# A change to a kernel

A Trainium2 kernel in raw Bass. Each change is traced through the code before it is run; then its result is given, and at the end why.

## The inputs

From the reference program:

~~~python
kernel_name = 'mk_seq_postln_d2_jaxref_r8_54e96c'
~~~

The reference program's inputs, by name, type and shape:

~~~text
L0_attn_x: float32 [2, 512, 512]
L0_attn_Wq_down: float32 [512, 64]
L0_attn_Wq_up: float32 [64, 512]
L0_attn_Wq_rope: float32 [512, 8192]
L0_attn_Wkv_down: float32 [512, 64]
L0_attn_Wk_up: float32 [64, 512]
L0_attn_Wv_up: float32 [64, 512]
L0_attn_Wk_rope: float32 [512, 64]
L0_attn_Wo: float32 [512, 512]
L0_ffn_w1: float32 [1376, 512]
L0_ffn_w3: float32 [1376, 512]
L0_ffn_w2: float32 [512, 1376]
L0_ffn_lora_A1: float32 [16, 512]
L0_ffn_lora_B1: float32 [1376, 16]
L0_ffn_lora_A3: float32 [16, 512]
L0_ffn_lora_B3: float32 [1376, 16]
L0_ffn_lora_A2: float32 [16, 1376]
L0_ffn_lora_B2: float32 [512, 16]
L1_attn_Wq: float32 [512, 4096]
L1_attn_Wk: float32 [512, 1024]
L1_attn_Wv: float32 [512, 1024]
L1_attn_Wo: float32 [4096, 512]
L1_ffn_weight: float32 [512, 512]
L1_ffn_bias: float32 [512]
L1_ffn_centroids: float32 [64, 512]
L1_ffn_assignments: int32 [512]
~~~

## The kernel

This version passes the check below. Parts that the changes do not touch are left out, as marked.

~~~python
import math
from contextlib import ExitStack
import concourse.bass as bass
from concourse import mybir
F32 = mybir.dt.float32
F32R = mybir.dt.float32r
ACT = mybir.ActivationFunctionType
ALU = mybir.AluOpType
AXX = mybir.AxisListType.X
P = 128
T = 1024
NB = 2
S = T // NB
D = 512
DC = D // P
TT = T // P
ST = S // P
# ... lines 18 to 20 left out
ROPE = 64
GH = 4
# ... lines 23 to 32 left out
def mla_stage(nc, ctx, dram, sb, groups=NG):
    SCALE = float((HD0 + ROPE) ** -0.5)
    own = ExitStack()
    with own:
        def buf(name, shape, dt=F32):
            return own.enter_context(nc.sbuf_tensor(name, shape, dt))
        def sem(name):
            return ctx.enter_context(nc.semaphore(name))
# ... lines 41 to 48 left out
        probs = buf("probs", [P, GH, ST, S])
# ... lines 50 to 58 left out
        V_slot, V_parts, V, O, ident = sb["V_slot"], sb["V_parts"], sb["V"], sb["X"], sb["ident"]
        ps_score = [own.enter_context(nc.psum_tensor(f"ps_score{i}", [P, 2, S], F32)) for i in range(2)]
        ps_max = [own.enter_context(nc.psum_tensor(f"ps_max{i}", [P, S], F32)) for i in range(2)]
        ps_x = own.enter_context(nc.psum_tensor("ps_x", [P, S], F32))
        ps_o = own.enter_context(nc.psum_tensor("ps_o", [P, S], F32))
        w_in = sem("wq_in")
        w_step = sem("wq_step")
        w_split = sem("wq_split")
# ... lines 67 to 84 left out
        o_taken = sem("o_taken")
# ... lines 86 to 102 left out
        gate_sp, gate_pool = sb["gate_sp"], sb["gate_pool"]
# ... lines 104 to 109 left out
        def bank(n):
# ... lines 111 to 116 left out
        hi = {"q": sb["X"][:, :, :].bitcast(F32R).rearrange("p t n -> p (t n)").rearrange("p (m t) -> p m t", m=DC),
              "k": halves[:, 0, :, :]}
        lo = {"q": Q1[:, :, :, :].rearrange("p b j s -> p (b j s)").rearrange("p (m t) -> p m t", m=DC),
# ... lines 120 to 216 left out
        def _(pool):
# ... lines 218 to 227 left out
            def values(g, b, n, first):
# ... lines 229 to 234 left out
                def part(slot, k):
# ... lines 236 to 289 left out
        def _(act):
            def high(n, b, pair, src=ps_x):
                act.wait_ge(q_made, 2 * n + pair + 1)
                for k in range(2):
                    ins = act.activation(Q2[0:ROPE, b, 2 * pair + k, :], src[k * ROPE:(k + 1) * ROPE, :], ACT.Copy)
# ... lines 295 to 364 left out
        def _(dve):
            def low(n, b, pair, src=ps_x):
                dve.wait_ge(q_high, 2 * n + pair + 1)
                for k in range(2):
                    ins = dve.tensor_tensor(Q1[ROPE:P, b, 2 * pair + k, :], src[k * ROPE:(k + 1) * ROPE, :],
# ... lines 370 to 375 left out
            def normalise(g, b, n):
                dve.wait_ge(o_turned, n + 1)
                outs = ps_x[:, :].rearrange("p (u m) -> p u m", u=ST * GH)
                dve.reciprocal(recip[:, :, :, :].rearrange("p t h a -> p (t h) a"), outs[:, :, VP * HD0:VP * HD0 + 1])\
                   .then_inc(r_made, 1)
                dve.tensor_reduce(o_sum[:, :, :, :].rearrange("p t h d -> p (t h) d"),
                                  outs[:, :, 0:VP * HD0].rearrange("p u (d k) -> p u d k", k=VP), axis=AXX, op=ALU.add)\
                   .then_inc(r_made, 1)
                dve.wait_ge(r_made, 2 * n + 2)
                dve.tensor_tensor(O[:, b * ST:(b + 1) * ST, bass.ds(g * GH * HD0, GH * HD0)].rearrange(
                    "p t (h d) -> p t h d", h=GH), o_sum[:, :, :, :],
                    recip[:, :, :, :].broadcast_to([P, ST, GH, HD0]), ALU.mult).then_inc(o_made, 1)
# ... lines 388 to 403 left out
            for n in range(NB, N_R):
                kind, m, b = jobs[n]
                dve.wait_ge(job_high, n + 1)
                dve.tensor_tensor(lo[kind][:, m, b * S:(b + 1) * S], bank(n), hi[kind][:, m, b * S:(b + 1) * S],
                                  ALU.subtract).then_inc(job_low, 1)
# ... lines 409 to 435 left out
        def _(pe):
# ... lines 437 to 471 left out
            def outputs(n, b, t):
                if t == V_FIRST:
                    pe.wait_ge(exped, 8 * (n + 1))
                    pe.wait_ge(v_in, 2 * n + 2)
                if t >= PAIRED:
                    for j in range(GH):
                        pe.matmul(ps_o[32 * j:32 * (j + 1), :], V_slot[:, b, t - PAIRED, j, :], probs[:, j, t, :],
                                  start=t == V_FIRST, stop=False)
                    return
                if t == FIRST_PAIRED:
                    pe.wait_ge(p_low, GH * (n + 1))
                for part in (p_hi, p_lo):
                    for j in range(GH):
                        last = pe.matmul(ps_o[32 * j:32 * (j + 1), :], V_parts[:, b, t, j, :], part[:, j, t, :],
                                         start=False, stop=t == V_LAST and part is p_lo)
                if t == V_LAST:
                    last.then_inc(pv_made, 1)
            def turn_o(n):
                pe.wait_ge(o_taken, n + 1)
# ... lines 491 to 552 left out
            def body(g, first, last):
                for b in range(NB):
# ... lines 555 to 557 left out
                    for kind, at in PE_ORDER:
# ... lines 559 to 565 left out
                        if kind == "T":
                            pe.wait_ge(max_taken, 16 * (n + 1))
                            for t in range(ST):
                                ins = pe.transpose(ps_max[0][0:GH, t * P:(t + 1) * P], row_max[:, t, :], ident[:, :])
                            ins.then_inc(max_turned, 1)
# ... lines 571 to 607 left out
GQ = 4
# ... lines 609 to 611 left out
def norm_stage(nc, ctx, name, sb, round, out=None, ahead=None):
    own = ExitStack()
    with own:
        X, ident = sb["X"], sb["ident"]
# ... lines 616 to 620 left out
        turned = [own.enter_context(nc.psum_tensor(f"{name}turned{i}", [P, DC, P], F32)) for i in range(4)]
        eps_set, mean_var, rooted, inverse = (sb["norm_" + s] for s in ("eps_set", "mean_var", "rooted", "inverse"))
# ... lines 623 to 628 left out
        def _(dve):
# ... lines 630 to 633 left out
            dve.reciprocal(dev[:, :], dev[:, :]).then_inc(inverse, 1)
            dve.wait_ge(inverse, TT + round)
            for t in range(TT):
                dve.tensor_scalar(X[:, t, :], X[:, t, :], moments[:, t, 0:1], dev[:, t:t + 1],
                                  ALU.subtract, ALU.mult).then_inc(normed, 1)
            if out is None:
                for t in range(TT):
                    dve.wait_ge(high, base + t + 1)
                    dve.tensor_tensor(sb["xl"][:, :, t * P:(t + 1) * P], turned[t % 4][:, :, :],
                                      sb["xh"][:, :, t * P:(t + 1) * P], ALU.subtract).then_inc(low, 1)
# ... lines 644 to 682 left out
    def buf(name, shape, dt=F32):
        m[name] = own.enter_context(nc.sbuf_tensor("ffn_" + name, shape, dt))
    def sem(name):
        m[name] = ctx.enter_context(nc.semaphore("ffn_" + name))
# ... lines 687 to 711 left out
def swiglu_lora_high(act, m, parts):
    act.wait_ge(m["lora_in"], 64)
    for part in parts:
# ... lines 715 to 717 left out
        act.activation(out, raw, ACT.Copy).then_inc(m["lora_high"], 1)
def swiglu_lora_low(dve, m, part):
    rows = [slice(32 * k, 32 * (k + 1)) for k in range(3)]
    dve.wait_ge(m["lora_high"], part + 1)
# ... lines 722 to 730 left out
    dve.tensor_tensor(out, raw, high, ALU.subtract).then_inc(m["lora_low"], 1)
def swiglu_w_high(act, m, s):
    act.wait_ge(m["raw_in"][s % RAW], 16 * (s // RAW + 1))
    act.activation(m["w_hi"][:, s % RING, :, :, :].rearrange("p i c n -> p (i c n)"), m["raw"][:, s % RAW, 0:W13],
                   ACT.Copy).then_inc(m["w_high"], 1)
# ... lines 736 to 741 left out
def swiglu_stage(nc, ctx, dram, sb, mem):
    own = ExitStack()
    with own:
        def buf(name, shape, dt=F32):
            return own.enter_context(nc.sbuf_tensor("ffn_" + name, shape, dt))
        def sem(name):
            return ctx.enter_context(nc.semaphore("ffn_" + name))
# ... lines 749 to 757 left out
        ident, stats = sb["ident"], sb["stats"]
# ... lines 759 to 781 left out
        taken = sem("taken")
# ... lines 783 to 785 left out
        o_taken = sem("o_taken")
# ... lines 787 to 790 left out
        for s in ("eps_set", "mean_var", "rooted", "inverse", "normed", "x_turned", "high", "low"):
            sb["norm_" + s] = ctx.enter_context(nc.semaphore("norm_" + s))
        eps_set, mean_var, rooted, inverse = (sb["norm_" + s] for s in ("eps_set", "mean_var", "rooted", "inverse"))
# ... lines 794 to 808 left out
        def _(pool):
            def second(s):
                pool.wait_ge(w2_high, s + 1)
                pool.tensor_tensor(w2_lo[:, s % RING, :], raw[:, s % RAW, W13:W13 + D], w2_hi[:, s % RING, :],
                                   ALU.subtract).then_inc(w2_low, 1)
# ... lines 814 to 820 left out
        def _(act):
            def take_o(t):
# ... lines 823 to 825 left out
                act.activation(oT[:, t % 2, :, :].rearrange("p c n -> p (c n)"), o_banks[t % 2][:, :], ACT.Copy)\
                   .then_inc(o_taken, 1)
# ... lines 828 to 830 left out
            def high_x(t):
                act.wait_ge(x_turned, t + 1)
                act.activation(xh[:, :, t * P:(t + 1) * P], x_banks[t % 4][:, :].rearrange("p (c n) -> p c n", c=DC),
                               ACT.Copy).then_inc(x_high, 1)
# ... lines 835 to 851 left out
            for s, (half, m) in enumerate(STEPS):
                if m == 0:
                    act.wait_ge(u_made, half + 1)
                    act.activation(u[:, :], ps_u[0:SLOTS, :], ACT.Copy, scale=LORA_SCALE).then_inc(u_high, 1)
# ... lines 856 to 860 left out
                act.activation(w2_hi[:, s % RING, :], raw[:, s % RAW, W13:W13 + D], ACT.Copy).then_inc(w2_high, 1)
# ... lines 862 to 872 left out
                act.activation(g_hi[:, s % 2, :], g[:, s % 2, :], ACT.Copy).then_inc(g_high, 1)
        @block.vector
        def _(dve):
            def fold(s):
                dve.wait_ge(delta, s + 1)
                dve.wait_ge(raw_in[s % RAW], 16 * (s // RAW + 1))
                dve.scalar_tensor_tensor(out=raw[:, s % RAW, W13:W13 + D], in0=ps_delta[:, :], scalar=LORA_SCALE,
                                         in1=raw[:, s % RAW, W13:W13 + D], op0=ALU.mult, op1=ALU.add).then_inc(folded, 1)
            def low_u(half):
                dve.wait_ge(u_high, half + 1)
                dve.scalar_tensor_tensor(out=u[64:SLOTS, :], in0=ps_u[64:SLOTS, :], scalar=LORA_SCALE,
                                         in1=u[64:SLOTS, :], op0=ALU.mult, op1=ALU.subtract).then_inc(u_low, 1)
            def add_out(half):
                dve.wait_ge(down, HT * (half + 1))
                for t in range(ST):
                    row = X[:, half * ST + t, :]
                    dve.tensor_tensor(row, ps_down[t][:, :], row, ALU.add).then_inc(taken, 1)
            def count_out(half):
                for t in range(ST):
                    dve.wait_ge(taken, half * ST + t + 1)
                    dve.bn_stats(sb["stats"][:, half * ST + t, :], X[:, half * ST + t, :]).then_inc(counted, 1)
            def low_x(t):
                dve.wait_ge(x_high, t + 1)
                dve.tensor_tensor(xl[:, :, t * P:(t + 1) * P], x_banks[t % 4][:, :].rearrange("p (c n) -> p c n", c=DC),
                                  xh[:, :, t * P:(t + 1) * P], ALU.subtract).then_inc(x_low, 1)
            dve.memset(eps[:, :], EPS).then_inc(eps_set, 1)
            for t in range(TT):
# ... lines 900 to 902 left out
                dve.tensor_tensor(X[:, t, :], y_banks[t % 2][:, :], x[:, t, :], ALU.add).then_inc(y_taken, 1)
# ... lines 904 to 910 left out
                dve.reciprocal(dev[:, t:t + 1], dev[:, t:t + 1]).then_inc(inverse, 1)
                dve.wait_ge(inverse, t + 1)
                dve.tensor_scalar(X[:, t, :], X[:, t, :], moments[:, t, 0:1], dev[:, t:t + 1],
                                  ALU.subtract, ALU.mult).then_inc(normed, 1)
                for part in {3: (0, 1), 4: (2,), 5: (3,), 6: (4,)}.get(t, ()):
                    swiglu_lora_low(dve, mem, part)
            for s, (half, m) in enumerate(STEPS):
# ... lines 918 to 925 left out
                if half and m == 1:
                    add_out(0)
# ... lines 928 to 931 left out
                dve.tensor_tensor(g[:, s % 2, :], ps_h[1][:, :], gate[:, :], ALU.mult).then_inc(g_made, 1)
                dve.wait_ge(g_high, s + 1)
                dve.tensor_tensor(g_lo[:, s % 2, :], g[:, s % 2, :], g_hi[:, s % 2, :], ALU.subtract).then_inc(g_low, 1)
                if half and m == 1:
                    count_out(0)
            add_out(1)
# ... lines 938 to 940 left out
        def _(pe):
            TERMS = ((0, 0), (1, 0), (0, 1))
            x = (xh, xl)
            def turn_o(t):
                if t >= 2:
                    pe.wait_ge(o_taken, t - 1)
                for c in range(DC):
                    last = pe.transpose(o_banks[t % 2][:, c * P:(c + 1) * P], X[:, t, c * P:(c + 1) * P], ident[:, :])
                last.then_inc(o_turned, 1)
            def merge(t):
                pe.wait_ge(o_taken, t + 1)
                if t >= 2:
                    pe.wait_ge(y_taken, t - 1)
                for c in range(DC):
                    last = pe.matmul(y_banks[t % 2][:, :], oT[:, t % 2, c, :], wo[:, c, :], start=c == 0, stop=c == DC - 1)
                last.then_inc(y_made, 1)
            def turn_x(t):
# ... lines 958 to 960 left out
                for c in range(DC):
                    last = pe.transpose(x_banks[t % 4][:, c * P:(c + 1) * P], X[:, t, c * P:(c + 1) * P], ident[:, :])
# ... lines 963 to 969 left out
            def low_rank(half):
                a = (mem["a_hi"], mem["a_lo"])
                k = 0
                for i, j in TERMS:
# ... lines 974 to 978 left out
            def project(s, half, m):
                pe.wait_ge(w_low, s + 1)
                w = (w_hi, w_lo)
                for i in range(2):
                    if s:
                        pe.wait_ge((gated, g_made)[i], s)
                    k = 0
                    for part, j in TERMS:
                        for c in range(DC):
                            pe.matmul(ps_h[i][:, :], w[part][:, s % RING, i, c, :], x[j][:, c, half * S:(half + 1) * S],
                                      start=k == 0, stop=False)
                            k += 1
                    if m == i == 0:
                        pe.wait_ge(u_low, half + 1)
                    pe.matmul(ps_h[i][:, :], mem["b"][:, i, m * P:(m + 1) * P], u[:, :], start=False, stop=True)\
                      .then_inc(hidden[i], 1)
            def project_down(s):
# ... lines 996 to 998 left out
                if half and m == 0:
                    pe.wait_ge(taken, ST)
                gs, ws = (g_hi, g_lo), (w2_hi, w2_lo)
                for t in range(ST):
                    for k, (i, j) in enumerate(TERMS):
# ... lines 1004 to 1008 left out
            for t in range(TT):
                if t + 1 < TT:
                    turn_o(t + 1)
                merge(t)
# ... lines 1013 to 1019 left out
            for s, (half, m) in enumerate(STEPS):
# ... lines 1021 to 1028 left out
                project(s, half, m)
# ... lines 1030 to 1032 left out
def gqa_memory(nc, own, ctx):
    m = {}
    for name, shape in (("wq_raw", [P, GQ, DC, P]), ("wkv_raw", [P, 2, DC, P]),
                        ("wo_raw", [P, GQ, D]),
                        ("tables", [P, 4, S])):
# ... lines 1038 to 1049 left out
def gqa_first_loads(sp, dram, m):
    gqa_load_qkv(sp, dram, m, 0)
    sp.dma_start(m["tables"][:, :, :], dram["tables"].rearrange("i p s -> p i s")).then_inc(m["tables_in"], 16)
    gqa_load_wo(sp, dram, m, 0)
def gqa_stage(nc, ctx, dram, sb, mem):
    own = ExitStack()
    with own:
        def buf(name, shape, dt=F32):
            return own.enter_context(nc.sbuf_tensor(name, shape, dt))
        def psum(name, shape):
            return own.enter_context(nc.psum_tensor(name, shape, F32))
        def sem(name):
            return ctx.enter_context(nc.semaphore("gqa_" + name))
        X, xh, xl, ident = sb["X"], sb["xh"], sb["xl"], sb["ident"]
        NU = GQ * NB
        wq_raw, wkv_raw, wo_raw, tables = (mem[name] for name in ("wq_raw", "wkv_raw", "wo_raw", "tables"))
        wq = [buf(f"wq_{k}", [P, GQ, DC, P], F32R) for k in ("hi", "lo")]
        wkv = [buf(f"wkv_{k}", [P, 2, DC, P], F32R) for k in ("hi", "lo")]
# ... lines 1068 to 1078 stand in the diff
        inverse = buf("inverse", [P, ST])
        mask = buf("mask_sb", [P, 2, P], F32R)
        mask_raw = buf("mask_raw", [P, 2, P])
        ps_s = [psum(f"ps_s{i}", [P, S]) for i in range(3)]
        place = {3: (0, 0), 2: (1, 0), 0: (1, 3 * P), 1: (2, 0)}
        ps_t = [psum(f"ps_t{i}", [P, S]) for i in range(2)]
        ps_r = [psum(f"ps_r{i}", [P, S]) for i in range(2)]
        ps_o = psum("ps_o1", [P, S])
        pieces = [[(0, 0)], [(1, 0), (3, 3 * P)], [(2, 0)]]
        tables_in = mem["tables_in"]
        mask_set = sem("mask_set")
        wqkv_in = mem["wqkv_in"]
        wo_in = mem["wo_in"]
        step = sem("step")
        wkv_split = sem("wkv_split")
        wq_split = sem("wq_split")
        wo_split = sem("wo_split")
        made = sem("made")
# ... lines 1097 to 1103 stand in the diff
        scored = sem("scored")
        maxed = sem("maxed")
        exped = sem("exped")
# ... lines 1107 to 1115 stand in the diff
        first_splits = [([w[:, i] for w in parts], raw[:, i], count)
                        for i in range(2) for parts, raw, count in ((wkv, wkv_raw, wkv_split), (wq, wq_raw, wq_split))]
        FIRST = len(first_splits)
        START, PER, TAKEN = 4, 3 * NU - 4, 3 * NU - 6
        def ring_query(u): return u
        def ring_next(k): return NU + k
        def ring_out(last, j): return (NU if last else NU + 4) + j
# ... lines 1123 to 1129 stand in the diff
            with engine.Fori(0, NKV - 1) as kv:
                body(kv, False)
            body(NKV - 1, True)
        @block.sync
        def _(sp):
            def body(kv, last):
                if not last:
                    sp.wait_ge(wkv_split, 2 * (kv + 1))
                    sp.sem_inc(gate_sp, 1)
                    sp.wait_ge(wq_split, GQ * (kv + 1))
                    sp.sem_inc(gate_sp, 1)
                    gqa_load_qkv(sp, dram, mem, kv + 1)
                    sp.wait_ge(wo_split, GQ * (kv + 1))
                    sp.sem_inc(gate_sp, 1)
# ... lines 1144 to 1146 left out
        def _(pool):
# ... lines 1148 to 1155 left out
            def split(parts, raw, count, at_step):
                pool.sem_inc(gate_pool, 1)
                hi, lo = parts
                pool.tensor_copy(hi, raw).then_inc(step, 1)
                pool.wait_ge(step, at_step)
                pool.tensor_tensor(lo, raw, hi, ALU.subtract).then_inc(count, 1)
            EACH = 2 + 2 * GQ
            def split_kv(i, at_step):
                split([w[:, i, :, :] for w in wkv], wkv_raw[:, i, :, :], wkv_split, at_step)
            def split_q(h, at_step):
# ... lines 1166 to 1195 stand in the diff
                        pool.wait_ge(made, START + PER * kv)
                    if u == 3 and not last:
                        pool.wait_ge(wqkv_in, 32 * (kv + 2))
                    kind, h = after[u]
                    if kind == "o" or not last:
                        n += 1
                        {"o": split_o, "kv": split_kv, "q": split_q}[kind](h, s + n)
# ... lines 1203 to 1256 stand in the diff
            run(act, body)
        @block.vector
# ... lines 1259 to 1276 stand in the diff
                        dve.wait_ge(scored, i + 1)
                    bank, at = place[t]
                    dve.tensor_reduce(minus_max[:, t:t + 1], ps_s[bank][:, at:at + (t + 1) * P], axis=AXX, op=ALU.max,
                                      negate=True).then_inc(maxed, 1)
            def normalise(i, u):
                dve.wait_ge(exped, ONE + ST * (i + 1))
                dve.reciprocal(inverse[:, :], sums[:, u % 2, :]).then_inc(inverted, 1)
# ... lines 1284 to 1297 stand in the diff
            dve.wait_ge(tables_in, 16)
            for n in range(START):
                rope(n, n, n % 2, 1 - n % 2, n, n % 2, n == 0, n == 1)
            def body(kv, last):
                r = START + RP * kv
                ring = START + PER * kv
                tk = START + TAKEN * kv
                i = NU * kv
                def add_out(j):
                    at = ring_out(last, j)
                    dve.wait_ge(made, ring + at + 1)
                    dve.tensor_tensor(X[:, j, :], ps_r[(START + at) % 2][:, :], X[:, j, :], ALU.add).then_inc(taken, 1)
                    if last:
                        dve.wait_ge(taken, tk + take_out(last, j) + 1)
# ... lines 1312 to 1333 stand in the diff
        @block.tensor
        def _(pe):
            TERMS = ((0, 0), (1, 0), (0, 1))
            x = (xh, xl)
            def project(w, sl, b, bank):
                k = 0
                for i, j in TERMS:
                    for c in range(DC):
                        last = pe.matmul(ps_r[bank][:, :], w[i][:, sl, c, :], x[j][:, c, b * S:(b + 1) * S],
                                         start=k == 0, stop=k == 3 * DC - 1)
                        k += 1
                last.then_inc(made, 1)
# ... lines 1346 to 1352 stand in the diff
                pe.wait_ge(r_low, rope + 1)
                pe.wait_ge(exped, ONE + ST * i)
                for t in (3, 2, 0, 1):
                    bank, at = place[t]
                    n = (t + 1) * P
                    out = ps_s[bank][:, at:at + n]
                    for k, (q, kk) in enumerate(TERMS):
                        pe.matmul(out, Q[q][:, b, t * P:(t + 1) * P], K[kk][:, b, 0:n], start=k == 0, stop=False)
                    last = pe.matmul(ps_s[bank][:, at + n - P:at + n], mask[:, 0, :], mask[:, 1, :],
                                     start=False, stop=True)
                last.then_inc(scored, 1)
# ... lines 1364 to 1391 stand in the diff
                        k += 1
                ins.then_inc(made, 1)
            pe.wait_ge(wkv_split, 1)
            project(wkv, 0, 0, 0)
            pe.wait_ge(wq_split, 1)
            project(wq, 0, 0, 1)
            pe.wait_ge(taken, 1)
            project(wkv, 0, 1, 0)
            pe.wait_ge(taken, 2)
            project(wq, 0, 1, 1)
            pe.wait_ge(mask_set, 4)
            def body(kv, last):
                tk = START + TAKEN * kv
                r = START + RP * kv
                i = NU * kv
                def query(u):
                    pe.wait_ge(wq_split, GQ * kv + u // 2 + 1)
                    if u < 4:
                        pe.wait_ge(v_taken, 2 * kv + u - 1)
                    else:
                        pe.wait_ge(taken, tk + take_query(u) - 1)
                    project(wq, u // 2, u % 2, (START + ring_query(u)) % 2)
                scores(i, 0, r - 3)
                pe.wait_ge(wkv_split, 2 * kv + 2)
                for b in range(NB):
                    pe.wait_ge(taken, tk + b - 1)
                    project(wkv, 1, b, (START + b) % 2)
# ... lines 1419 to 1454 stand in the diff
    for name, shape, dt in (("w_dense", [P, DC, D], F32), ("cent", [P, DC, NCL], F32), ("bias_sb", [1, D], F32),
                            ("assign_i", [NCL, D], mybir.dt.int32)):
        m[name] = own.enter_context(nc.sbuf_tensor(name, shape, dt))
    for name in ("cent_in", "w_in", "small_in"):
        m[name] = ctx.enter_context(nc.semaphore("cl_" + name))
    return m
def cluster_loads(sp, dram, m):
    sp.dma_start(m["cent"][:, :, :], dram["centroids"].rearrange("(c p) n -> p c n", p=P)).then_inc(m["cent_in"], 16)
# ... lines 1463 to 1465 left out
def cluster_stage(nc, ctx, sb, mem):
    own = ExitStack()
    with own:
        def buf(name, shape, dt=F32):
            return own.enter_context(nc.sbuf_tensor(name, shape, dt))
        def sem(name):
            return ctx.enter_context(nc.semaphore("cl_" + name))
        X, xh, xl, ident = sb["X"], sb["xh"], sb["xl"], sb["ident"]
# ... lines 1474 to 1480 left out
        which = buf("which", [NCL, 1])
# ... lines 1482 to 1515 left out
        taken = sem("taken")
# ... lines 1517 to 1525 left out
        def _(act):
            act.wait_ge(w_in, 16)
            act.activation(wh[:, :, :], w[:, :, :], ACT.Copy).then_inc(w_done, 1)
            for b in range(NB):
                act.wait_ge(turnable, b + 1)
                act.activation(logits_T[:, b, :], (ps_c, ps_h)[b][0:NCL, :], ACT.Copy).then_inc(turn_taken, 1)
            act.wait_ge(shifted, 1)
            act.activation(soft[:, :, :], soft[:, :, :], ACT.Exp, scale=1.0 / TEMPERATURE).then_inc(exped, 1)
        @block.vector
        def _(dve):
            n = [0]
            def after(ins):
                n[0] += 1
                ins.then_inc(step, 1)
# ... lines 1540 to 1542 left out
            dve.tensor_tensor(cl[:, :, :], cent[:, :, :], ch[:, :, :], ALU.subtract).then_inc(cent_done, 1)
            dve.wait_ge(w_done, 1)
            dve.tensor_tensor(wl[:, :, :], w[:, :, :], wh[:, :, :], ALU.subtract).then_inc(w_done, 1)
# ... lines 1546 to 1548 left out
            dve.tensor_tensor(bias_l[:, :], bias[:, :], bias_h[:, :], ALU.subtract).then_inc(bias_done, 1)
# ... lines 1550 to 1553 left out
            dve.tensor_tensor(soft[:, :, :], ps_l[:, :, :], top[:, :, :].broadcast_to([P, TT, NCL]),
                              ALU.subtract).then_inc(shifted, 1)
            dve.wait_ge(exped, 1)
            after(dve.tensor_reduce(total[:, :, 0], soft[:, :, :], axis=AXX, op=ALU.add))
            after(dve.reciprocal(total[:, :, 0], total[:, :, 0]))
            after(dve.tensor_tensor(soft[:, :, :], soft[:, :, :], total[:, :, :].broadcast_to([P, TT, NCL]), ALU.mult))
# ... lines 1560 to 1566 left out
            dve.tensor_scalar(onehot[:, :], assign[:, :], which[:, 0:1], chosen[:, 0:1], ALU.is_equal, ALU.mult)\
# ... lines 1568 to 1570 left out
            for t in range(TT):
                dve.wait_ge(made, t + 1)
                dve.scalar_tensor_tensor(out=dense[:, t % 2, :], in0=ps_d[t % 4][:, :], scalar=query[:, t:t + 1],
                                         in1=column[:, :], op0=ALU.mult, op1=ALU.mult).then_inc(taken, 1)
                dve.wait_ge(taken, t + 1)
                dve.tensor_tensor(X[:, t, :], X[:, t, :], dense[:, t % 2, :], ALU.add).then_inc(added, 1)
# ... lines 1577 to 1580 left out
        def _(pe):
            TERMS = ((0, 0), (1, 0), (0, 1))
            x = (xh, xl)
            pe.wait_ge(cent_done, 1)
            for b in range(NB):
                k = 0
                for i, j in TERMS:
# ... lines 1588 to 1592 left out
            for b in range(NB):
                pe.wait_ge(turn_taken, b + 1)
                for t in range(ST):
                    last = pe.transpose(ps_l[:, b * ST + t, :], logits_T[:, b, t * P:(t + 1) * P],
                                        ident[0:NCL, 0:NCL])
# ... lines 1598 to 1600 left out
            def dense_tile(t):
                if t >= 4:
                    pe.wait_ge(taken, t - 3)
# ... lines 1604 to 1621 left out
def program(nc, dram, out):
    for name in ("content_q", "content_k"):
        dram[name] = nc.dram_tensor(name, (NH0, PARTS * HD0, T), F32, kind="Internal").ap()
    with ExitStack() as ctx:
        def keep(stack, name, shape, dt=F32):
            sb[name] = stack.enter_context(nc.sbuf_tensor(name, shape, dt))
        sb = {name: ctx.enter_context(nc.semaphore(name)) for name in ("gate_sp", "gate_pool")}
# ... lines 1629 to 1635 left out
        sb["wo0_in"] = ctx.enter_context(nc.semaphore("wo0_in"))
# ... lines 1637 to 1657 left out
def layouts(i):
# ... lines 1659 to 1676 left out
    sin = np.concatenate([-np.sin(angle), np.sin(angle)], 0).astype(np.float32)
# ... lines 1678 to 1715 left out
~~~

## The check

Each version is built for the chip and then run in the instruction-level simulator with its race detector on. The run must end, and the outputs must be finite and agree with the reference within bounds. A version can fail by a data race, a semaphore race, a deadlock, NaN or inf, wrong values, a read of memory that it has not written, or a refusal by the build. The simulator fills memory that was never written with NaN and refuses most reads of bytes that still belong to an earlier tile. The race detector takes semaphore waits and drains, with what follows from them, as order. Queue order serves between TensorE's matmuls and transposes, except in the row-tile case below; on another engine it does not order a compute instruction's write after an earlier compute instruction's read, whatever the distance. It also counts as data races, when nothing orders them, two engines on one PSUM bank and 32-partition quadrant, reads included; two matmuls from different row tiles of one tiling mode into one bank and quadrant; and two Pool instructions in which different Q7 cores both read or both write the same 16 partitions, the cores being counted from each operand's start partition. A wait on an engine's compute instruction covers its earlier compute instructions. Most reads of SBUF or PSUM bytes last written under another tensor's name are refused, padding included.

## Change 1, to the kernel above

~~~diff
--- before.py
+++ after.py
@@ -1068,11 +1068,15 @@
         wo = [buf(f"wo_{k}", [P, GQ, D], F32R) for k in ("hi", "lo")]
         K = [buf(f"k_{k}", [P, NB, S], F32R) for k in ("hi", "lo")]
         Q = [buf(f"q_{k}", [P, 2, S], F32R) for k in ("hi", "lo")]
-        V = buf("v1", [P, NB, ST, P])
-        by_sin = buf("by_sin", [P, S])
+        V = [buf(f"v_{k}", [P, NB, ST, P], F32R) for k in ("hi", "lo")]
+        by_sin = buf("by_sin", [P, 2, S])
         roped = buf("roped", [P, 2, S])
-        probs = buf("probs1", [P, 2, ST, S])
-        probsT = buf("probsT", [P, 3, S])
+        ROWS = [P * t * (t + 1) // 2 for t in range(ST + 1)]
+        probs = buf("probs1", [P, 2, ROWS[ST]])
+        TURNED = [(0, S), (S, S), (2 * S, 2 * P)]
+        probsT = [buf(f"probsT_{k}", [P, 2 * S + 2 * P], F32R) for k in ("hi", "lo")]
+        values_T = probs[:, 1, 0:NB * S].rearrange("p (b s) -> p b s", b=NB)
+        o_raw = buf("o_raw", [P, 2, S])
         O = [buf(f"o_{k}", [P, NB, GQ, S], F32R) for k in ("hi", "lo")]
         minus_max = buf("minus_max", [P, ST])
         sums = buf("sums", [P, 2, ST])
@@ -1097,7 +1101,8 @@
         taken = sem("taken")
         v_taken = sem("v_taken")
         v_turned = sem("v_turned")
-        v_ready = sem("v_ready")
+        v_high = sem("v_high")
+        v_low = sem("v_low")
         summed = sem("summed")
         r_high = sem("r_high")
         r_low = sem("r_low")
@@ -1107,9 +1112,11 @@
         inverted = sem("inverted")
         normed = sem("normed")
         turned = sem("turned")
-        t_taken = sem("t_taken")
+        t_high = sem("t_high")
+        t_low = sem("t_low")
+        o_step = sem("o_step")
         pv_made = sem("pv_made")
-        o_high = sem("o_high")
+        o_taken = sem("o_taken")
         o_low = sem("o_low")
         counted = sem("counted")
         gate_sp, gate_pool = sb["gate_sp"], sb["gate_pool"]
@@ -1123,7 +1130,7 @@
         def take_query(u): return u - 2
         def take_next(k): return NU - 2 + k
         def take_out(last, j): return (NU - 2 if last else NU + 2) + j
-        ONE = 1
+        ONE, TWO = 1, 2
         RP = NU + 2
         block = own.enter_context(nc.Block())
         def run(engine, body):
@@ -1166,30 +1173,47 @@
                 split([w[:, h, :, :] for w in wq], wq_raw[:, h, :, :], wq_split, at_step)
             def split_o(h, at_step):
                 split([w[:, h, :] for w in wo], wo_raw[:, h, :], wo_split, at_step)
-            def rope(n, at, parts):
+            def rope(n, at, parts, take):
+                pool.wait_ge(taken, take + 1)
+                pool.sem_inc(gate_pool, 1)
+                pool.tensor_tensor(roped[:, at, :], roped[:, at, :], by_sin[:, at, :], ALU.add).then_inc(summed, 1)
                 pool.wait_ge(summed, n + 1)
                 pool.sem_inc(gate_pool, 1)
                 pool.tensor_copy(parts[0], roped[:, at, :]).then_inc(r_high, 1)
                 pool.wait_ge(r_high, n + 1)
+                pool.sem_inc(gate_pool, 1)
                 pool.tensor_tensor(parts[1], roped[:, at, :], parts[0], ALU.subtract).then_inc(r_low, 1)
-            def rope_key(n, b):
-                rope(n, 0, [k[:, b, :] for k in K])
-            def rope_query(n, u, at):
-                rope(n, at, [q[:, u % 2, :] for q in Q])
+            def rope_key(n, b, take):
+                rope(n, 0, [k[:, b, :] for k in K], take)
+            def rope_query(n, u, at, take):
+                rope(n, at, [q[:, u % 2, :] for q in Q], take)
+            def split_out(i, u):
+                pool.wait_ge(o_taken, ONE + i + 1)
+                pool.sem_inc(gate_pool, 1)
+                pool.tensor_copy(O[0][:, u % 2, u // 2, :], o_raw[:, u % 2, :]).then_inc(o_step, 1)
+                pool.wait_ge(o_step, i + 1)
+                pool.sem_inc(gate_pool, 1)
+                pool.tensor_tensor(O[1][:, u % 2, u // 2, :], o_raw[:, u % 2, :], O[0][:, u % 2, u // 2, :],
+                                   ALU.subtract).then_inc(o_low, 1)
+            pool.sem_inc(o_low, TWO)
             for b in range(NB):
-                rope_key(2 * b, b)
-                rope_query(2 * b + 1, b, 1)
+                rope_key(2 * b, b, 2 * b)
+                rope_query(2 * b + 1, b, 1, 2 * b + 1)
             pool.wait_ge(wq_split, 2)
             for h in range(2, GQ):
                 split_q(h, FIRST + h - 1)
             def body(kv, last):
                 r = START + RP * kv
                 s = FIRST + GQ - 2 + EACH * kv
+                tk = START + TAKEN * kv
+                i = NU * kv
                 n = 0
                 after = {2: ("o", 0), 3: ("kv", 0), 4: ("q", 0), 5: ("o", 1), 6: ("o", 2), 7: ("o", 3)}
                 for u in range(2, NU):
                     pool.wait_ge(scored, NU * kv + u - 1)
-                    rope_query(r + u - 2, u, u % 2)
+                    rope_query(r + u - 2, u, u % 2, tk + take_query(u))
+                    if u >= 4:
+                        split_out(i + u - 4, u - 4)
                     if u == 2:
                         pool.wait_ge(wo_in, 16 * (kv + 1))
                         pool.sem_inc(gate_pool, 1)
@@ -1203,54 +1227,70 @@
                 if not last:
                     for b in range(NB):
                         pool.wait_ge(scored, NU * kv + NU - 1 + b)
-                        rope_key(r + NU - 2 + 2 * b, b)
-                        rope_query(r + NU - 1 + 2 * b, b, 1)
+                        rope_key(r + NU - 2 + 2 * b, b, tk + take_next(2 * b))
+                        if b == 1:
+                            split_out(i + NU - 3, NU - 3)
+                            split_out(i + NU - 2, NU - 2)
+                        rope_query(r + NU - 1 + 2 * b, b, 1, tk + take_next(2 * b + 1))
                         if b == 0:
+                            split_out(i + NU - 4, NU - 4)
                             split_kv(1, s + n + 1)
+                    split_out(i + NU - 1, NU - 1)
                     for h in range(1, GQ):
                         split_q(h, s + n + 1 + h)
+                else:
+                    for u in range(NU - 4, NU):
+                        split_out(i + u, u)
             run(pool, body)
         @block.scalar
         def _(act):
             def values(kv, b):
                 act.wait_ge(made, START + PER * kv + b + 1)
-                act.activation(probsT[:, b, :], ps_r[(START + b) % 2][:, :], ACT.Copy).then_inc(v_taken, 1)
+                act.activation(values_T[:, b, :], ps_r[(START + b) % 2][:, :], ACT.Copy).then_inc(v_taken, 1)
             def turned_values(kv, b):
                 act.wait_ge(v_turned, NB * kv + b + 1)
-                act.activation(V[:, b, :, :], ps_t[b][:, :].rearrange("p (t n) -> p t n", t=ST), ACT.Copy)\
-                   .then_inc(v_ready, 1)
-            def softmax(i, u):
-                for k, t in enumerate((3, 2, 0, 1)):
+                act.activation(V[0][:, b, :, :], ps_t[b][:, :].rearrange("p (t n) -> p t n", t=ST), ACT.Copy)\
+                   .then_inc(v_high, 1)
+            def softmax(i, u, part):
+                for k, t in list(enumerate((3, 2, 0, 1)))[part]:
                     act.wait_ge(maxed, ST * i + (3 if k == 1 else k + 1))
                     bank, at = place[t]
                     n = (t + 1) * P
-                    act.activation(probs[:, u % 2, t, 0:n], ps_s[bank][:, at:at + n], ACT.Exp,
+                    act.activation(probs[:, u % 2, ROWS[t]:ROWS[t] + n], ps_s[bank][:, at:at + n], ACT.Exp,
                                    bias=minus_max[:, t:t + 1], accum_out=sums[:, u % 2, t:t + 1]).then_inc(exped, 1)
             def take_turned(kv, u, k):
                 act.wait_ge(turned, 3 * (NU * kv + u) + k + 1)
-                n = S if k < 2 else 2 * P
-                act.activation(probsT[:, k, 0:n], ps_t[(u + k) % 2][:, 0:n], ACT.Copy).then_inc(t_taken, 1)
+                at, n = TURNED[k]
+                act.activation(probsT[0][:, at:at + n], ps_t[(u + k) % 2][:, 0:n], ACT.Copy).then_inc(t_high, 1)
             def take_outputs(kv, u):
                 i = NU * kv + u
                 act.wait_ge(pv_made, i + 1)
-                act.activation(O[0][:, u % 2, u // 2, :], ps_o[:, :], ACT.Copy).then_inc(o_high, 1)
+                act.wait_ge(o_low, i + 1)
+                act.activation(o_raw[:, u % 2, :], ps_o[:, :], ACT.Copy).then_inc(o_taken, 1)
             act.sem_inc(exped, ONE)
+            act.sem_inc(o_taken, ONE)
             act.wait_ge(wqkv_in, 32)
             for parts, raw, _ in first_splits:
                 act.activation(parts[0], raw, ACT.Copy).then_inc(step, 1)
             def body(kv, last):
                 i = NU * kv
-                softmax(i, 0)
+                ALL, BEGIN, REST = slice(0, ST), slice(0, 1), slice(1, ST)
+                softmax(i, 0, ALL)
                 values(kv, 0)
                 values(kv, 1)
                 turned_values(kv, 0)
                 turned_values(kv, 1)
                 for u in range(1, NU):
+                    softmax(i + u, u, BEGIN)
+                    if u >= 2:
+                        take_turned(kv, u - 2, 2)
+                    softmax(i + u, u, REST)
+                    if u >= 2:
+                        take_outputs(kv, u - 2)
                     take_turned(kv, u - 1, 0)
                     take_turned(kv, u - 1, 1)
-                    softmax(i + u, u)
-                    take_turned(kv, u - 1, 2)
-                    take_outputs(kv, u - 1)
+                take_turned(kv, NU - 2, 2)
+                take_outputs(kv, NU - 2)
                 for k in range(3):
                     take_turned(kv, NU - 1, k)
                 take_outputs(kv, NU - 1)
@@ -1259,18 +1299,14 @@
         def _(dve):
             def rope(n, ring, bank, keys, take, at, first=False, second=False):
                 dve.wait_ge(made, ring + 1)
-                if not first:
-                    dve.wait_ge(summed, n)
                 if not first and not second:
                     dve.wait_ge(r_low, n - 1)
                 cos, sin = tables[:, 2 * keys, :], 2 * keys + 1
                 ps = ps_r[bank]
                 h = P // 2
-                dve.tensor_tensor(by_sin[0:h, :], ps[h:P, :], tables[0:h, sin, :], ALU.mult)
-                dve.tensor_tensor(by_sin[h:P, :], ps[0:h, :], tables[h:P, sin, :], ALU.mult)
+                dve.tensor_tensor(by_sin[0:h, at, :], ps[h:P, :], tables[0:h, sin, :], ALU.mult)
+                dve.tensor_tensor(by_sin[h:P, at, :], ps[0:h, :], tables[h:P, sin, :], ALU.mult)
                 dve.tensor_tensor(roped[:, at, :], ps[:, :], cos, ALU.mult).then_inc(taken, 1)
-                dve.wait_ge(taken, take + 1)
-                dve.tensor_tensor(roped[:, at, :], roped[:, at, :], by_sin[:, :], ALU.add).then_inc(summed, 1)
             def maxima(i):
                 for k, t in enumerate((3, 2, 0, 1)):
                     if k == 0:
@@ -1284,14 +1320,19 @@
                 dve.wait_ge(inverted, i + 1)
                 for t in range(ST):
                     n = (t + 1) * P
-                    ins = dve.tensor_scalar(probs[:, u % 2, t, 0:n], probs[:, u % 2, t, 0:n], inverse[:, t:t + 1],
-                                            None, ALU.mult)
+                    row = probs[:, u % 2, ROWS[t]:ROWS[t + 1]]
+                    ins = dve.tensor_scalar(row, row, inverse[:, t:t + 1], None, ALU.mult)
                 ins.then_inc(normed, 1)
-            def low_o(i, u):
-                dve.wait_ge(o_high, i + 1)
-                dve.tensor_tensor(O[1][:, u % 2, u // 2, :], ps_o[:, :], O[0][:, u % 2, u // 2, :], ALU.subtract)\
-                   .then_inc(o_low, 1)
-            dve.sem_inc(o_low, ONE)
+            def low_values(kv, b):
+                dve.wait_ge(v_high, NB * kv + b + 1)
+                dve.tensor_tensor(V[1][:, b, :, :], ps_t[b][:, :].rearrange("p (t n) -> p t n", t=ST), V[0][:, b, :, :],
+                                  ALU.subtract).then_inc(v_low, 1)
+            def low_turned(i, u, k):
+                dve.wait_ge(t_high, 3 * i + k + 1)
+                at, n = TURNED[k]
+                dve.tensor_tensor(probsT[1][:, at:at + n], ps_t[(u + k) % 2][:, 0:n], probsT[0][:, at:at + n],
+                                  ALU.subtract).then_inc(t_low, 1)
+            dve.sem_inc(t_low, TWO)
             for k, ((hi, lo), raw, count) in enumerate(first_splits):
                 dve.wait_ge(step, k + 1)
                 dve.tensor_tensor(lo, raw, hi, ALU.subtract).then_inc(count, 1)
@@ -1312,22 +1353,32 @@
                         dve.bn_stats(sb["stats"][:, j, :], X[:, j, :]).then_inc(counted, 1)
                 maxima(i)
                 normalise(i, 0)
+                for b in range(NB):
+                    low_values(kv, b)
                 rope(r, ring + ring_query(2), (START + ring_query(2)) % 2, 0, tk, 0)
+                def rope_next(at):
+                    rope(r + NU - 2 + at, ring + ring_next(at), (START + ring_next(at)) % 2, 1 - at % 2,
+                         tk + take_next(at), at % 2)
                 for u in range(1, NU):
                     maxima(i + u)
-                    normalise(i + u, u)
+                    if u >= 2:
+                        low_turned(i + u - 2, u - 2, 2)
                     if u < NU - 2:
                         rope(r + u, ring + ring_query(u + 2), (START + ring_query(u + 2)) % 2, 0, tk + u, u % 2)
-                        low_o(i + u - 1, u - 1)
-                    else:
-                        for k in range(2) if not last else ():
-                            at = 2 * (u % 2) + k
-                            rope(r + NU - 2 + at, ring + ring_next(at), (START + ring_next(at)) % 2, 1 - k, tk + take_next(at), k)
-                        low_o(i + u - 1, u - 1)
+                    elif not last:
+                        for at in (0, 1) if u == NU - 2 else (2,):
+                            rope_next(at)
+                    normalise(i + u, u)
+                    low_turned(i + u - 1, u - 1, 0)
+                    low_turned(i + u - 1, u - 1, 1)
+                low_turned(i + NU - 2, NU - 2, 2)
+                if not last:
+                    rope_next(3)
+                low_turned(i + NU - 1, NU - 1, 0)
+                low_turned(i + NU - 1, NU - 1, 1)
                 add_out(0)
-                add_out(1)
-                low_o(i + NU - 1, NU - 1)
-                for j in range(2, TT):
+                low_turned(i + NU - 1, NU - 1, 2)
+                for j in range(1, TT):
                     add_out(j)
             run(dve, body)
             dve.wait_ge(counted, TT)
@@ -1346,7 +1397,7 @@
             def turn_values(kv, b):
                 pe.wait_ge(v_taken, NB * kv + b + 1)
                 for t in range(ST):
-                    last = pe.transpose(ps_t[b][:, t * P:(t + 1) * P], probsT[:, b, t * P:(t + 1) * P], ident[:, :])
+                    last = pe.transpose(ps_t[b][:, t * P:(t + 1) * P], values_T[:, b, t * P:(t + 1) * P], ident[:, :])
                 last.then_inc(v_turned, 1)
             def scores(i, u, rope):
                 b = u % 2
@@ -1364,28 +1415,33 @@
             def turn(i, u, k):
                 if k == 0:
                     pe.wait_ge(normed, i + 1)
-                if k == 2:
-                    pe.wait_ge(t_taken, 3 * i + 1)
+                pe.wait_ge(t_low, TWO + 3 * i + k - 1)
                 for tile, at in pieces[k]:
                     for t in range(tile, ST):
                         last = pe.transpose(ps_t[(u + k) % 2][:, at + (t - tile) * P:at + (t - tile + 1) * P],
-                                            probs[:, u % 2, t, tile * P:(tile + 1) * P], ident[:, :])
+                                            probs[:, u % 2, ROWS[t] + tile * P:ROWS[t] + (tile + 1) * P], ident[:, :])
                 last.then_inc(turned, 1)
             def outputs(i, u):
                 b = u % 2
-                pe.wait_ge(o_low, ONE + i)
-                for k, piece in enumerate(pieces):
-                    pe.wait_ge(t_taken, 3 * i + k + 1)
-                    for tile, at in piece:
-                        last = pe.matmul(ps_o[:, tile * P:S], V[:, b, tile, :], probsT[:, k, at:at + S - tile * P],
-                                         start=tile == 0, stop=k == 2)
+                pe.wait_ge(o_taken, ONE + i)
+                for p, vs in ((0, (0, 1)), (1, (0,))):
+                    for k, piece in enumerate(pieces):
+                        pe.wait_ge((t_high, t_low)[p], (0, TWO)[p] + 3 * i + k + 1)
+                        for v in vs:
+                            for tile, at in piece:
+                                at += TURNED[k][0]
+                                last = pe.matmul(ps_o[:, tile * P:S], V[v][:, b, tile, :],
+                                                 probsT[p][:, at:at + S - tile * P],
+                                                 start=tile == p == v == 0, stop=k == 2 and p == 1)
                 last.then_inc(pv_made, 1)
-            def merge(last, tk, j):
+            def merge(last, tk, i, j):
                 at = ring_out(last, j)
                 pe.wait_ge(taken, tk + take_out(last, j) - 1)
                 k = 0
-                for o, w in TERMS:
-                    for h in range(GQ):
+                for h in range(GQ):
+                    if j % ST == 0 and h >= GQ - 2:
+                        pe.wait_ge(o_low, TWO + i + 2 * h + j // ST + 1)
+                    for o, w in TERMS:
                         ins = pe.matmul(ps_r[(START + at) % 2][:, :],
                                         O[o][:, j // ST, h, (j % ST) * P:(j % ST + 1) * P], wo[w][:, h, :],
                                         start=k == 0, stop=k == 3 * GQ - 1)
@@ -1419,36 +1475,44 @@
                 query(2)
                 for b in range(NB):
                     turn_values(kv, b)
+                def key_next(b):
+                    pe.wait_ge(wkv_split, 2 * kv + 3)
+                    pe.wait_ge(taken, tk + take_next(2 * b) - 1)
+                    project(wkv, 0, b, (START + ring_next(2 * b)) % 2)
+                def query_next(b):
+                    pe.wait_ge(wq_split, GQ * (kv + 1) + 1)
+                    pe.wait_ge(taken, tk + take_next(2 * b + 1) - 1)
+                    project(wq, 0, b, (START + ring_next(2 * b + 1)) % 2)
                 for u in range(1, NU):
                     scores(i + u, u, r + u - 2)
-                    if u == 1:
-                        pe.wait_ge(v_ready, NB * (kv + 1))
-                    turn(i + u - 1, u - 1, 0)
-                    turn(i + u - 1, u - 1, 1)
+                    if u >= 2:
+                        turn(i + u - 2, u - 2, 2)
                     if u < NU - 2:
                         query(u + 2)
                     elif not last:
-                        b = u % 2
-                        pe.wait_ge(wkv_split, 2 * kv + 3)
-                        pe.wait_ge(taken, tk + take_next(2 * b) - 1)
-                        project(wkv, 0, b, (START + ring_next(2 * b)) % 2)
-                        pe.wait_ge(wq_split, GQ * (kv + 1) + 1)
-                        pe.wait_ge(taken, tk + take_next(2 * b + 1) - 1)
-                        project(wq, 0, b, (START + ring_next(2 * b + 1)) % 2)
-                    turn(i + u - 1, u - 1, 2)
-                    outputs(i + u - 1, u - 1)
-                for k in range(3):
-                    turn(i + NU - 1, NU - 1, k)
+                        key_next(u % 2)
+                        if u == NU - 2:
+                            query_next(0)
+                    if u >= 2:
+                        outputs(i + u - 2, u - 2)
+                    if u == 1:
+                        pe.wait_ge(v_low, NB * (kv + 1))
+                    turn(i + u - 1, u - 1, 0)
+                    turn(i + u - 1, u - 1, 1)
+                turn(i + NU - 2, NU - 2, 2)
+                if not last:
+                    query_next(1)
+                outputs(i + NU - 2, NU - 2)
+                turn(i + NU - 1, NU - 1, 0)
+                turn(i + NU - 1, NU - 1, 1)
                 pe.wait_ge(wo_split, GQ * (kv + 1))
-                pe.wait_ge(o_low, ONE + i + NU - 1)
-                merge(last, tk, 0)
-                merge(last, tk, 1)
+                merge(last, tk, i, 0)
+                turn(i + NU - 1, NU - 1, 2)
+                merge(last, tk, i, 1)
+                merge(last, tk, i, 2)
                 outputs(i + NU - 1, NU - 1)
-                merge(last, tk, 2)
-                merge(last, tk, 3)
-                pe.wait_ge(o_low, ONE + i + NU)
-                for j in range(ST, TT):
-                    merge(last, tk, j)
+                for j in range(3, TT):
+                    merge(last, tk, i, j)
             run(pe, body)
 def cluster_memory(nc, own, ctx):
     m = {}
~~~

### Trace

1. The hunks in order.
   - Buffers: `V` and `probsT` become hi/lo F32R pairs, `by_sin` gets two slots, and `probs` is packed by `ROWS`. `values_T` aliases `probs` slot 1, and `o_raw` is new.
   - Semaphores: `v_high`, `v_low`, `t_high`, `t_low`, `o_step` and `o_taken` replace `v_ready`, `t_taken` and `o_high`. `TWO` is added.
   - Pool: it takes over the rope add and gains `split_out`.
   - ACT: V goes through `values_T`, softmax is split into `BEGIN` and `REST`, and outputs are taken two trips late.
   - DVE: the `summed` wait and the add go; `low_values` and `low_turned` arrive; the ropes and `add_out` are reordered.
   - PE: `turn` waits on `t_low`, `outputs` runs three terms, `merge` puts h outermost, and turn 2 and outputs move to trip u for item u-2.

2. Shapes. `ROWS` is [0, 128, 384, 768, 1280]. Row t therefore has (t+1)·128 columns, which matches `ROWS[t]:ROWS[t + 1]` in `normalise` and the Exp write. `TURNED` covers 0..511, 512..1023 and 1024..1279 of 1280 columns. Tile 3 of piece 1 lands at 512+384 = 896..1023. Per partition, `V` grows 4 KiB, `by_sin` 2, `probsT` 4 and `o_raw` 4, while `probs` shrinks 6. The net is 8 KiB and the whole total cannot be formed. Both matmul operands in `outputs` are F32R.

3. Rope. Does dropping `dve.wait_ge(summed, n)` expose `by_sin`? DVE waits `r_low` >= n-1, so ropes 0..n-2 have been consumed, and slot `at` alternates with n. Pool waits `taken` at `take + 1`; that increment sits on the third DVE multiply and covers the two before it. The takes are 0..5 for the queries, 6..9 for the next ropes, then 10+j for outputs, 18 in all, equal to `TAKEN`. `rope_next(3)` is issued before `add_out(0)`, so the count order holds.

4. `ps_t` banks. The items n = 3i+k alternate banks. `turn` waits `t_low` >= 2+n-1, meaning items 0..n-2 are finished by DVE, and DVE itself waited for ACT's `t_high`. For n=0 the threshold is 1 and the initial 2 satisfies it; the V contents of the banks are released by the `v_low` wait at u=1. This is consistent.

5. `probsT` overwrite. Is a hi piece of u-1 written while `outputs(u-2)` still reads it? On PE, `outputs(u-2)` precedes `turn(u-1, 0)`, and ACT waits `turned`, which covers earlier PE work. DVE follows through `t_high`. For piece 2, `turn(u-2, 2)` follows `outputs(u-3)`. The reuse is ordered.

6. `values_T`. ACT writes slot 1 after `made` for the V projection, which comes after the previous group's `turn(7, 2)` on PE. Softmax u=1 overwrites it only after `scores(1)`, issued after `turn_values`. This alias is ordered.

7. `o_raw` and `O`. `take_outputs(i)` waits `o_low` >= i+1, which with the initial 2 means i-1 splits, so item i-2 has left the slot. The Pool order of splits is 0..3 at u=4..7, then 4, 5, 6, 7. `merge(0)` waits for items 4 and 6, and `merge(4)` for items 5 and 7. Items 0..3 follow from `outputs(6)` waiting for `take_outputs(5)`, which itself waited for splits through 3. No cycle appears: Pool at u=4 needs `take_outputs(0)`, which ACT reaches at u=2, and `rope_query(4)` precedes it.

8. `ps_o`. `start=tile == p == v == 0` is true only for the first matmul, which covers all 512 columns. `outputs` waits `o_taken` >= ONE+i, so i takes are complete.

9. `probs` slots. There are two, indexed `u % 2`, so u and u-2 share one. The new PE trip is `scores(i + u, u, ...)`, then `turn(i + u - 2, u - 2, 2)`. The new ACT trip is `softmax(i + u, u, BEGIN)`, then `take_turned(kv, u - 2, 2)`, then `REST`. Does anything make BEGIN wait for the last turn of u-2?

10. First trip of that kind, kv=0, u=2. `BEGIN = slice(0, 1)` selects k=0, t=3. ACT waits `maxed` >= 4·2+1 = 9 and writes `probs[:, 0, 768:1280]`. `maxed` reaches 9 from the first reduce of `maxima(2)`, which needs `scored` >= 3, raised by the last matmul of `scores(2)`. `turn(0, 0, 2)` is issued after that matmul. `pieces[2]` is `[(2, 0)]`, so it reads t=2 at 384+256 and t=3 at 768+256 = 1024..1151 of slot 0. These last columns lie inside the ACT write.

11. Other waits that might help. `turn(0, 0, 2)` waits `t_low` >= 3, which concerns piece 0 of item 0 and not ACT's Exp. ACT's wait on `turned` >= 3 comes only in `take_turned(0, 0, 2)`, after BEGIN. ACT's earlier waits in trip u=1 reach `turned` >= 2, pieces 0 and 1. DVE's `low_turned(0, 0, 2)` also comes after `maxima(2)`. So the PE read and the ACT write have no path between them in either direction.

12. Middle and last trips. At u=5, `softmax` writes slot 1 row 3 while `turn(3, 2)` reads slot 1 row 3. At u=7, the same holds with item 5. The old order turned u-1 after `scores(u)`, in the other slot; the move to u-2 creates the overlap. `REST` follows the `turned` wait, so row 2 is safe. The Trainium skill's architecture page says the engines run in parallel and are ordered only by semaphores, so PE queue order gives ACT nothing.

13. Weighing. The shape, bank and counter checks close. The unordered pair on `probs` row 3 exists on every schedule and first occurs at u=2 of the first group. If the write wins, values would also be wrong, but the detector meets the race itself. The forecast is a data race between PE's transpose read and ACT's Exp write.

Verdict before the run: it fails with a data race (chance of passing: 4 in 100).

### Result

The version failed with a data race.

~~~text
RaceCondition: Single-core race (core 0)
WRITE(probs1) without proper synchronization with prior op READ(probs1) which is PE instruction #7868, but this WRITE is only synchronized with PE instructions through #7866.
Prior Instruction I-6394 :  PE Matmult out=[dt.float32@ps_t0_set+128:[[512, 128], [1, 128]]] in=[dt.float32@ident_set:[[128, 128], [1, 128]], dt.float32@probs1_set+1024:[[2560, 128], [1, 128]]] start_tensor_calc=True stop_tensor_calc=True is_transpose=True tile_size=(128, 128) tile_position=(0, 0)  update:S[gqa_turned]++1
Current Instruction I-5130 : ACT Activation wait:S[gqa_maxed]>=R[Activation_tmp_5127] out=[dt.float32@probs1_set+768:[[2560, 128], [1, 512]], dt.float32@sums_set+3:[[8, 128], [1, 1]]] in=[dt.float32@ps_s0_set:[[512, 128], [1, 512]], dt.float32@minus_max_set+3:[[4, 128], [1, 1]], 1, 0] func=ActivationFunctionType.Exp  update:S[gqa_exped]++1
~~~

## Why change 1 failed

Another version passed the same check. Against the failing version:

~~~diff
--- before.py
+++ after.py
@@ -1281,6 +1281,8 @@
                 turned_values(kv, 0)
                 turned_values(kv, 1)
                 for u in range(1, NU):
+                    if u >= 2:
+                        act.wait_ge(turned, 3 * (i + u - 1))
                     softmax(i + u, u, BEGIN)
                     if u >= 2:
                         take_turned(kv, u - 2, 2)
~~~

The change delays the third turn by one trip: in trip u, PE runs `scores(i + u, u, ...)` and then `turn(i + u - 2, u - 2, 2)`. `probs` has two slots chosen by `u % 2`, so items u-2 and u share one. That turn reads `ROWS[3] + 256` = 1024 up to 1151 of row t=3. ACT's `softmax(i + u, u, BEGIN)` handles t=3 first and writes 768 to 1279 of the same slot, but its only printed wait is on `maxed`. The chain behind `maxed` goes back to the `scored` increment of `scores`, which PE issues before the turn. ACT waits for the turn's `turned` increment only afterwards, in `take_turned(kv, u - 2, 2)`.

The message shows this pair: a PE transpose reading `probs1_set+1024`, and an ACT Exp writing 512 columns at `probs1_set+768`. PE is known finished only through #7866, while the read is #7868.

The repair adds `act.wait_ge(turned, 3 * (i + u - 1))` before `BEGIN`. Item i+u-2's third turn raises `turned` to exactly 3(i+u-1), so the read precedes the write. This cures the race.

A chip could be harmed: the Trainium skill's architecture page says engines run in parallel and synchronise only through semaphores, so Exp may overwrite probabilities not yet transposed. Not run on a chip.

The trace in hindsight. The forecast was right. Steps 9 to 11 decided it: shared slot, write of 768 to 1279 against a read from 1024, and a `turned` wait that comes too late. The message prints offsets 768 and 1024 and the wait on `gqa_maxed`.

Step 13 stands: the code gives the pair no order on any schedule, and the `u >= 2` tests make u=2 the first trip that has it, though the printed instruction pair alone does not identify u or the group.

Step 7 also stands in "Items 0..3 follow from `outputs(6)`": `merge(0)` precedes `outputs(7)`, whose predecessor `outputs(6)` waits `o_taken` >= ONE+i+6, so takes 0 to 5 are done, and take 5 waits `o_low` >= i+6, which with TWO means splits 0 to 3.

The repaired version's pass supports the closed counter checks in the simulator.

To carry over. When a read of a two-slot buffer is delayed by one trip, check that the next writer of that slot waits for the read's own completion, and not for an earlier instruction of the same engine.
